# A change to a kernel

A Trainium2 kernel in raw Bass. Each change is traced through the code before it is run; then its result is given, and at the end why.

## The inputs

From the reference program:

~~~python
kernel_name = 'mk_adaln_d1_jaxref_r8_52db2d'
~~~

The reference program's inputs, by name, type and shape:

~~~text
L0_attn_x: float32 [8, 1024, 128]
L0_attn_Wq: float32 [128, 128]
L0_attn_Wk: float32 [128, 128]
L0_attn_Wv: float32 [128, 128]
L0_attn_Wbeta: float32 [128, 16]
L0_attn_b_beta: float32 [16]
L0_attn_Wo: float32 [128, 128]
L0_attn_b_o: float32 [128]
L0_attn_ln_g: float32 [128]
L0_attn_ln_b: float32 [128]
L0_ffn_ln_gamma: float32 [128]
L0_ffn_ln_beta: float32 [128]
L0_ffn_gate_w: float32 [8, 128]
L0_ffn_w1: float32 [8, 256, 128]
L0_ffn_w2: float32 [8, 128, 256]
L0_c: float32 [8, 128]
L0_wmod: float32 [128, 768]
~~~

## The kernel

This version passes the check below. Parts that the changes do not touch are left out, as marked.

~~~python
from contextlib import ExitStack
import concourse.bass as bass
from concourse import mybir
F32 = mybir.dt.float32
F32R = mybir.dt.float32r
U32 = mybir.dt.uint32
ALU = mybir.AluOpType
ACT = mybir.ActivationFunctionType
AX_X = mybir.AxisListType.X
P = 128
TILES = 4
TOK = TILES * P
EPS = 1e-5
GATE_FLOOR = 0.25
EXP_SQUARINGS = 2
SPLIT = (0, 1, 3, 4)
class Group:
    def __init__(self, b, k):
        self.b, self.k = b, k
    def __add__(self, n):
        return Group(self.b, self.k + n)
    def __sub__(self, n):
        return Group(self.b, self.k - n)
    @property
    def slot(self):
        return self.k % 2
    @property
    def number(self):
        return 2 * self.b + self.k
    @property
    def batch(self):
        return self.b + self.k // 2
def exists(group):
    return not isinstance(group.b, int) or group.number >= 0
def nth(group, per, n):
    return (2 * per) * group.b + (per * group.k + n)
def turn(group, by=16):
    return by * group.b + by * (group.k // 2 + 1)
def adaln_moe_kernel(nc, x, cT, wmod, wq, wk, wv, wbeta, b_beta, wo, vectors, gateT,
                     w1T, w2T, out):
    GROUPS = x.shape[0]
    BATCHES = cT.shape[1]
    HEADS = wbeta.shape[1]
    D = P // HEADS
    E = gateT.shape[1]
    assert GROUPS == 2 * BATCHES and E == 8
    with ExitStack() as ctx:
        def sb(name, shape, dt=F32):
            return ctx.enter_context(nc.sbuf_tensor(name, shape, dt))
        def psum(name, shape):
            return ctx.enter_context(nc.psum_tensor(name, shape, F32))
        def sem(name):
            return ctx.enter_context(nc.semaphore(name))
        up_ps = psum("up_ps", [P, 3, TOK])
        down_ps = psum("down_ps", [P, 2, TOK])
        ps0 = psum("ps0", [P, TOK])
        ps1 = psum("ps1", [P, TOK])
        ps2 = psum("ps2", [P, TOK])
        W2_SPLIT = max(SPLIT) + 1
# ... lines 60 to 73 left out
        Q, K, V, BETA, OUT = range(5)
# ... lines 75 to 95 left out
        row_cols = sb("row_cols", [P, BATCHES, 4])
        scale_h = sb("scale_h", [P, BATCHES])
        rows = sb("rows", [P, BATCHES, 4, P])
        SCALE_A, SHIFT_A, SCALE_B, SHIFT_B = range(4)
# ... lines 100 to 105 left out
        ln1_nmr = sb("ln1_nmr", [P, TILES])
        n1_tm = sb("n1_tm", [P, TOK])
        h_cm = sb("h_cm", [P, TOK])
        h_hi = sb("h_hi", [P, TOK], F32R)
        h_lo = sb("h_lo", [P, TOK], F32R)
        beta_tanh = sb("beta_tanh", [P, TOK])
        beta_cm = sb("beta_cm", [P, TOK])
        vsum_cm = sb("vsum_cm", [P, TOK])
        kv_cm = sb("kv_cm", [P, TOK])
        state_cm = sb("state_cm", [P, 2, TOK])
        o_cm = sb("o_cm", [P, TOK])
        o_hi = sb("o_hi", [P, TOK], F32R)
        o_lo = sb("o_lo", [P, TOK], F32R)
        z_cm = sb("z_cm", [P, TOK])
        xb_tm = sb("xb_tm", [P, 2, TOK])
        lnz_bn = sb("lnz_bn", [P, TILES, 6])
        lnz_mv = sb("lnz_mv", [P, TILES, 2])
        lnz_ve = sb("lnz_ve", [P, TILES])
        lnz_r = sb("lnz_r", [P, TILES])
        lnz_neg = sb("lnz_neg", [P, TILES])
        lnz_nmr = sb("lnz_nmr", [P, TILES])
        nz_tm = sb("nz_tm", [P, TOK])
        nza_tm = sb("nza_tm", [P, TOK])
        x2_tm = sb("x2_tm", [P, 4 * TOK])
# ... lines 130 to 177 left out
        consts = sem("consts")
# ... lines 179 to 181 left out
        mods_ps_done = sem("mods_ps_done")
        mod_cols_done = sem("mod_cols_done")
        half_b_beta_done = sem("half_b_beta_done")
        attn_split = sem("attn_split")
# ... lines 186 to 202 left out
        n1_done = sem("n1_done")
        n1_turned = sem("n1_turned")
        h_done = sem("h_done")
        h_hi_done = sem("h_hi_done")
        h_lo_done = sem("h_lo_done")
        beta_ps_done = sem("beta_ps_done")
        v_ps_done = sem("v_ps_done")
        k_ps_done = sem("k_ps_done")
        q_ps_done = sem("q_ps_done")
        beta_tanh_done = sem("beta_tanh_done")
        vsum_done = sem("vsum_done")
        beta_done = sem("beta_done")
        kv_done = sem("kv_done")
        scan_done = sem("scan_done")
        o_done = sem("o_done")
# ... lines 218 to 221 left out
        xb_done = sem("xb_done")
        z_turned = sem("z_turned")
        lnz_bn_done = sem("lnz_bn_done")
        lnz_mv_done = sem("lnz_mv_done")
        lnz_ve_done = sem("lnz_ve_done")
        lnz_r_done = sem("lnz_r_done")
        lnz_neg_done = sem("lnz_neg_done")
        lnz_nmr_done = sem("lnz_nmr_done")
        nz_done = sem("nz_done")
        nza_done = sem("nza_done")
        x2_done = sem("x2_done")
# ... lines 233 to 277 left out
        gated_turned = sem("gated_turned")
        out_done = sem("out_done")
        block = ctx.enter_context(nc.Block())
        def run(engine, slot):
            def step(experts, late, early):
                for s in range(E):
                    slot(s, experts, late, early)
            step(None, None, Group(0, 0))
            step(None, Group(0, 0), Group(0, 1))
            for k in range(2):
                step(Group(0, k), Group(0, k + 1), Group(0, k + 2))
            with engine.Fori(1, BATCHES - 2) as b:
                for k in range(2):
                    step(Group(b, k), Group(b, k + 1), Group(b, k + 2))
            for k in range(2):
                step(Group(BATCHES - 2, k), Group(BATCHES - 2, k + 1), Group(BATCHES - 2, k + 2))
            last = BATCHES - 1
            step(Group(last, 0), Group(last, 1), None)
            step(Group(last, 1), None, None)
        def tile(t):
            return slice(t * P, (t + 1) * P)
        def tiles_of(rows):
            return lambda t: rows[:, tile(t)]
        CHUNKS = 2 * E
        UP_BANK = [0, 1, 2] * 5 + [1]
        def chunk_before(c):
            for back in range(1, CHUNKS):
                if UP_BANK[(c - back) % CHUNKS] == UP_BANK[c]:
                    return (c - back) % CHUNKS, int(c < back)
        split_before = [sum(e < n for e in SPLIT) for n in range(E + 1)]
        NS = len(SPLIT)
        def first_of_all(g):
            return isinstance(g.b, int) and g.number == 0
        def has_next(g):
            return not (isinstance(g.b, int) and g.number + 1 >= GROUPS)
        def row_of(which, g, tiles=None):
            batch = g.batch
            if tiles is None:
                start = batch * (4 * P) + which * P
                flat = rows[:].rearrange("p b w c -> p (b w c)")
                return flat[:, start:start + P] if isinstance(start, int) else flat[:, bass.ds(start, P)]
            at = slice(batch, batch + 1) if isinstance(batch, int) else bass.ds(batch, 1)
            return rows[:, at, which, :].broadcast_to([P, TILES, P])
        def batch_col(cols_of_batches, g):
            batch = g.batch
            return cols_of_batches[:, batch:batch + 1] if isinstance(batch, int) \
                else cols_of_batches[:, bass.ds(batch, 1)]
        def x2_of(g, first=0, width=TOK):
            start = (g.batch % 2) * (2 * TOK) + (g.slot * TOK + first)
            return x2_tm[:, start:start + width] if isinstance(start, int) else x2_tm[:, bass.ds(start, width)]
        def settle(engine):
            engine.nop(nofuse=True)
        def by_tile(rows):
            return rows.rearrange("p (t c) -> p t c", t=TILES)
        def row_bank(b):
            return down_ps[:, b % 2, :]
        def gb_of(g):
            return batch_col(gates[:, 1, :], g)
        @block.sync
        def _(sp):
            def load_x(g):
                if exists(g - 2):
                    sp.wait_ge(n1_done, nth(g - 2, 1, 1))
                    settle(sp)
                    sp.wait_ge(xb_done, nth(g - 2, 1, 1))
                settle(sp)
                sp.dma_start(x_tm[:, g.slot, :], x[g.number]).then_inc(x_loaded[g.slot], 16)
# ... lines 345 to 355 left out
            def slot(s, experts, late, early):
                if s == 1 and early and has_next(early) and not first_of_all(early):
                    load_x(early + 1)
                if s == 0 and experts:
                    sp.wait_ge(comb_em_done, nth(experts, 1, 1))
                    settle(sp)
                    if exists(experts - 1):
                        sp.wait_ge(comb_spread, nth(experts - 1, E, E))
                        settle(sp)
                    sp.dma_start(comb_row[0:1, :], comb_em[:]).then_inc(row_loaded, 16)
                if s == 7 and experts and exists(experts - 1):
                    store(experts - 1)
            def store(g):
                sp.wait_ge(out_done, nth(g, 1, 1))
                settle(sp)
                sp.dma_start(out[g.number], out_tm[:, g.slot, :]).then_inc(stored[g.slot], 16)
# ... lines 372 to 376 left out
        def _(pool):
# ... lines 378 to 387 left out
            def rstd(g, mv, mv_done, ve, ve_done, r, r_done, r_used):
                pool.wait_ge(mv_done, nth(g, 1, 1))
                settle(pool)
                nc.gpsimd.tensor_scalar(ve[:], mv[:, :, 1], 1.0, EPS, ALU.mult, ALU.add).then_inc(ve_done, 1)
                pool.wait_ge(ve_done, nth(g, 1, 1))
                if exists(g - 1):
                    pool.wait_ge(r_used, nth(g - 1, 1, 1))
                nc.gpsimd.tensor_tensor(r[:], ve[:], minus_half[:], ALU.pow).then_inc(r_done, 1)
            def shift(g, mv, neg, neg_done, r, r_done, nmr, nmr_done):
                nc.gpsimd.tensor_scalar(neg[:], mv[:, :, 0], -1.0, 0.0, ALU.mult, ALU.add).then_inc(neg_done, 1)
                pool.wait_ge(neg_done, nth(g, 1, 1))
                settle(pool)
                pool.wait_ge(r_done, nth(g, 1, 1))
                nc.gpsimd.tensor_tensor(nmr[:], neg[:], r[:], ALU.mult).then_inc(nmr_done, 1)
            def ln1_scales(g):
                rstd(g, ln1_mv, ln1_mv_done, ln1_ve, ln1_ve_done, ln1_r, ln1_r_done, n1_done)
                shift(g, ln1_mv, ln1_neg, ln1_neg_done, ln1_r, ln1_r_done, ln1_nmr, ln1_nmr_done)
            def spread(g, e):
                if e == 0:
                    pool.wait_ge(row_loaded, nth(g, 16, 16))
                if e >= 4:
                    pool.wait_ge(scaled_done, nth(g, E, e - 3))
                elif exists(g - 1):
                    pool.wait_ge(scaled_done, nth(g - 1, E, e + 5))
                settle(pool)
                nc.gpsimd.partition_broadcast(comb_cm[:, e % 4, :], comb_row[0:1, e * TOK:(e + 1) * TOK], P)\
                    .then_inc(comb_spread, 1)
            def add_expert(g, e):
                pool.wait_ge(scaled_done, nth(g, E, e + 1))
                if e >= 2:
                    pool.wait_ge(sum_done, nth(g, E - 1, e - 1))
                nc.gpsimd.tensor_tensor(sum_cm[:, g.slot, :], sum_cm[:, g.slot, :], scaled_cm[:, e % 2, :], ALU.add)\
                    .then_inc(sum_done, 1)
            def slot(s, experts, late, early):
                if experts and s == 0 and exists(experts - 1):
                    add_expert(experts - 1, E - 1)
                if late:
                    if s == 0:
                        rstd(late, lnz_mv, lnz_mv_done, lnz_ve, lnz_ve_done, lnz_r, lnz_r_done, nz_done)
                        shift(late, lnz_mv, lnz_neg, lnz_neg_done, lnz_r, lnz_r_done, lnz_nmr, lnz_nmr_done)
                    if s == 2:
                        rstd(late, ln2_mv, ln2_mv_done, ln2_ve, ln2_ve_done, ln2_r, ln2_r_done, n2_done)
                        shift(late, ln2_mv, ln2_neg, ln2_neg_done, ln2_r, ln2_r_done, ln2_nmr, ln2_nmr_done)
                if early and s == 1:
                    pool.wait_ge(h_hi_done, nth(early, 1, 1))
                    if exists(early - 1):
                        pool.wait_ge(q_ps_done, nth(early - 1, 1, 1))
                    nc.gpsimd.tensor_tensor(h_lo[:], h_cm[:], h_hi[:].bitcast(F32), ALU.subtract)\
                        .then_inc(h_lo_done, 1)
                if experts:
                    if s == 0:
                        spread(experts, 0)
                    elif s == 1:
                        spread(experts, 1)
                        spread(experts, 2)
                    elif s < 7:
                        spread(experts, s + 1)
                    if s >= 2:
                        add_expert(experts, s - 1)
                if late and s == 4:
                    rstd(late, ln3_mv, ln3_mv_done, ln3_ve, ln3_ve_done, ln3_r, ln3_r_done, logits_scaled)
                if early:
                    if s == (7 if first_of_all(early) else 5):
                        if first_of_all(early):
                            pool.wait_ge(rows_done, 1)
                        elif first_of_all(early - 2):
                            pool.wait_ge(rows_done, BATCHES)
                        if exists(early - 2):
                            pool.wait_ge(x2_done, nth(early - 2, 1, 1))
                        settle(pool)
                        nc.gpsimd.tensor_tensor(by_tile(xb_tm[:, early.slot, :]), by_tile(x_tm[:, early.slot, :]),
                                                row_of(SHIFT_A, early, TILES), ALU.add).then_inc(xb_done, 1)
                    if s == 5 and first_of_all(early):
                        pool.wait_ge(w2_hi_done, 1)
                        nc.gpsimd.tensor_tensor(w2_lo[:], w2[:, 0:W2_SPLIT], w2_hi[:].bitcast(F32), ALU.subtract)\
                            .then_inc(w2_split, 1)
                    if s == 6 and has_next(early):
                        ln1_scales(early + 1)
            ln1_scales(Group(0, 0))
            run(pool, slot)
            add_expert(Group(BATCHES - 1, 1), E - 1)
        @block.scalar
        def _(act):
            act.dma_start(cols[:, 1:6], vectors).then_inc(s_weights["cols"], 16)
            act.dma_start(cols[:, 0:1], b_beta.rearrange("(h o) -> h o", o=1).broadcast_to([HEADS, D]))\
                .then_inc(s_weights["cols"], 16)
            act.dma_start(gate[:], gateT).then_inc(s_weights["gate"], 16)
            act.wait_ge(consts, 5)
            nc.scalar.activation(table_warm[:], minus_half[:], ACT.Gelu)
            act.wait_ge(s_weights["c"], 16)
            nc.scalar.activation(c_tanh[:], c_sb[:], ACT.Tanh, scale=0.5).then_inc(silu_tanh_done, 1)
            def first_norm(g):
                act.wait_ge(ln1_nmr_done, nth(g, 1, 1))
                if exists(g - 1):
                    act.wait_ge(n1_turned, nth(g - 1, 1, 1))
                normalize(n1_tm, tiles_of(x_tm[:, g.slot, :]), ln1_r, ln1_nmr, n1_done)
            def normalize(dst, src, r, nmr, done):
                for t in range(TILES):
                    ins = nc.scalar.activation(dst[:, tile(t)], src(t), ACT.Identity, scale=r[:, t:t + 1],
                                               bias=nmr[:, t:t + 1])
                ins.then_inc(done, 1)
            def gelu(g, e):
                for f in range(2):
                    c = 2 * e + f
                    act.wait_ge(up_done, nth(g, CHUNKS, c + 1))
                    if f == 0:
                        if e >= 2:
                            act.wait_ge(down_done, nth(g, E, e - 1))
                        elif exists(g - 1):
                            act.wait_ge(down_done, nth(g - 1, E, e + 7))
                    if e in SPLIT:
# ... lines 499 to 502 left out
            def gate_sum(g):
                act.wait_ge(sum_done, nth(g, E - 1, E - 1))
                if exists(g - 1):
                    act.wait_ge(gated_turned, nth(g - 1, 1, 1))
                settle(act)
                nc.scalar.activation(gated_cm[:], sum_cm[:, g.slot, :], ACT.Copy, scale=gb_of(g))\
                    .then_inc(gated_done, 1)
            def copy_rows(b):
                act.wait_ge(rows_ps_done, b + 1)
                nc.scalar.activation(rows[:, b].rearrange("p w c -> p (w c)"), row_bank(b), ACT.Copy)\
                    .then_inc(rows_done, 1)
            def slot(s, experts, late, early):
                if late and first_of_all(late) and s < BATCHES - 1:
                    copy_rows(s + 1)
                if s == 7 and late:
                    act.wait_ge(root_done, nth(late, 1, 1))
                    for n in range(EXP_SQUARINGS):
                        if n:
                            act.wait_ge(squared, nth(late, EXP_SQUARINGS, n))
                        elif exists(late - 1):
                            act.wait_ge(exp_sum_done, nth(late - 1, 1, 1))
                        nc.scalar.activation(powers[:, n + 1], powers[:, n], ACT.Square).then_inc(squared, 1)
                if experts and s == 0:
                    act.wait_ge(comb_turned, nth(experts, 1, 1))
                    if exists(experts - 1):
                        act.wait_ge(row_loaded, nth(experts - 1, 16, 16))
                    nc.scalar.activation(comb_em[:], ps2[0:E * TILES, 0:P], ACT.Copy).then_inc(comb_em_done, 1)
                if experts and s < 7:
                    gelu(experts, s + 1)
                if s == 7 and late:
                    gelu(late, 0)
                if late and s == 1:
                    act.wait_ge(lnz_nmr_done, nth(late, 1, 1))
                    if exists(late - 1):
                        act.wait_ge(nza_done, nth(late - 1, 1, 1))
                    normalize(nz_tm, tiles_of(ps0), lnz_r, lnz_nmr, nz_done)
                if late and s == 3:
                    act.wait_ge(ln2_nmr_done, nth(late, 1, 1))
                    if exists(late - 1):
                        act.wait_ge(n2c_done, nth(late - 1, 1, 1))
                    settle(act)
                    normalize(n2_tm, lambda t: x2_of(late, t * P, P), ln2_r, ln2_nmr, n2_done)
                if early and s == 7 and has_next(early):
                    first_norm(early + 1)
                if s == 5 and experts and exists(experts - 1):
                    gate_sum(experts - 1)
                if early:
                    if s == 0:
                        act.wait_ge(n1_turned, nth(early, 1, 1))
                        if first_of_all(early):
                            act.wait_ge(mod_cols_done, 1)
                        if exists(early - 1):
                            act.wait_ge(z_done, nth(early - 1, 1, 1))
                        settle(act)
                        nc.scalar.activation(h_cm[:], ps1[:], ACT.Identity, scale=batch_col(scale_h[:], early),
                                             bias=batch_col(mods[:, 0, :], early)).then_inc(h_done, 1)
                        act.wait_ge(h_done, nth(early, 1, 1))
                        if exists(early - 1):
                            act.wait_ge(q_ps_done, nth(early - 1, 1, 1))
                        nc.scalar.activation(h_hi[:], h_cm[:], ACT.Copy).then_inc(h_hi_done, 1)
                        if first_of_all(early):
                            act.wait_ge(s_weights["w1"], 16)
                            nc.scalar.activation(w1_hi[:], w1[:], ACT.Copy).then_inc(w1_hi_done, 1)
                    if s == 2:
                        act.wait_ge(beta_ps_done, nth(early, 1, 1))
                        if first_of_all(early):
                            act.wait_ge(half_b_beta_done, 1)
                        if exists(early - 1):
                            act.wait_ge(beta_done, nth(early - 1, 1, 1))
                        nc.scalar.activation(beta_tanh[:], ps1[:], ACT.Tanh, scale=0.5, bias=half_b_beta[:])\
                            .then_inc(beta_tanh_done, 1)
                        act.wait_ge(beta_tanh_done, nth(early, 1, 1))
                        if exists(early - 1):
                            act.wait_ge(scan_done, nth(early - 1, 1, 1))
                        nc.scalar.activation(beta_cm[:], beta_tanh[:], ACT.Identity, scale=0.5, bias=half[:])\
                            .then_inc(beta_done, 1)
                        act.wait_ge(v_ps_done, nth(early, 1, 1))
                        if exists(early - 1):
                            act.wait_ge(kv_done, nth(early - 1, 1, 1))
                        nc.scalar.activation(vsum_cm[:], ps0[:], ACT.Copy).then_inc(vsum_done, 1)
                        if first_of_all(early):
                            act.wait_ge(s_weights["w2"], 16)
                            nc.scalar.activation(w2_hi[:], w2[:, 0:W2_SPLIT], ACT.Copy).then_inc(w2_hi_done, 1)
                    if s == 5:
                        act.wait_ge(o_done, nth(early, 1, 1))
                        if exists(early - 1):
                            act.wait_ge(out_ps_done, nth(early - 1, 1, 1))
                        nc.scalar.activation(o_hi[:], o_cm[:], ACT.Copy).then_inc(o_hi_done, 1)
                        if first_of_all(early):
                            copy_rows(0)
                if late:
                    if s == 4:
                        act.wait_ge(h2_turned, nth(late, 1, 1))
                        if exists(late - 2):
                            act.wait_ge(up_done, nth(late - 2, CHUNKS, CHUNKS))
                        nc.scalar.activation(h2_hi[:, late.slot, :], ps2[:], ACT.Copy).then_inc(h2_hi_done, 1)
                    if s == 6:
                        act.wait_ge(below_done, nth(late, 1, 1))
                        if exists(late - 1):
                            act.wait_ge(root_done, nth(late - 1, 1, 1))
                        nc.scalar.activation(exp_tanh[:], below[:], ACT.Tanh, scale=0.5 / 2 ** EXP_SQUARINGS)\
                            .then_inc(exp_tanh_done, 1)
            first_norm(Group(0, 0))
            run(act, slot)
            gate_sum(Group(BATCHES - 1, 1))
        @block.vector
        def _(dve):
            done = [0]
            def then(ins):
                done[0] += 1
                ins.then_inc(setup_step, 1)
                dve.wait_ge(setup_step, done[0])
            def first_stats(g):
                dve.wait_ge(x_loaded[g.slot], turn(g))
                stats(g, tiles_of(x_tm[:, g.slot, :]), ln1_bn, ln1_bn_done, ln1_mv, ln1_mv_done, ln1_nmr_done)
            def stats(g, src, bn, bn_done, mv, mv_done, mv_used):
                settle(dve)
                for t in range(TILES):
                    ins = nc.vector.bn_stats(bn[:, t, :], src(t))
                ins.then_inc(bn_done, 1)
                dve.wait_ge(bn_done, nth(g, 1, 1))
                if exists(g - 1):
                    dve.wait_ge(mv_used, nth(g - 1, 1, 1))
                settle(dve)
                for t in range(TILES):
                    ins = nc.vector.bn_aggr(mv[:, t, :], bn[:, t, :])
                ins.then_inc(mv_done, 1)
            first_stats(Group(0, 0))
            dve.wait_ge(silu_tanh_done, 1)
            then(nc.vector.tensor_scalar(c_sig[:], c_tanh[:], 0.5, 0.5, ALU.mult, ALU.add))
# ... lines 633 to 635 left out
            def by_head(row):
                return row.rearrange("p (h d) -> p h d", h=HEADS)
            def repeated(row):
                return row.rearrange("p (h o) -> p h o", o=1).broadcast_to([P, HEADS, D])
            dve.wait_ge(s_weights["wbeta"], 16)
            nc.vector.tensor_copy(by_head(attn_w[:, BETA, :]), repeated(wbeta_sb[:]))
            dve.wait_ge(s_weights["wv"], 16)
            nc.vector.tensor_reduce(head_sums[:, 0, :], by_head(wv_sb[:]), AX_X, ALU.add)
            dve.wait_ge(mods_ps_done, 1)
            nc.vector.tensor_copy(mods[:, 0, :], ps0[:, 0:BATCHES])
            nc.vector.tensor_scalar(scale_h[:], ps0[:, BATCHES:2 * BATCHES], 1.0, None, ALU.add)\
                .then_inc(mod_cols_done, 1)
            dve.wait_ge(s_weights["wq"], 16)
            then(nc.vector.tensor_reduce(head_sums[:, 1, :], by_head(wq_sb[:]), AX_X, ALU.add))
# ... lines 650 to 673 left out
            def scale_expert(g, e):
                dve.wait_ge(down_done, nth(g, E, e + 1))
                dve.wait_ge(comb_spread, nth(g, E, e + 1))
                if e == 0:
                    if exists(g - 2):
                        dve.wait_ge(gated_done, nth(g - 2, 1, 1))
                    dst = sum_cm[:, g.slot, :]
                else:
                    if e >= 3:
                        dve.wait_ge(sum_done, nth(g, E - 1, e - 2))
                    elif exists(g - 1):
                        dve.wait_ge(sum_done, nth(g - 1, E - 1, 6 if e == 2 else 7))
                    dst = scaled_cm[:, e % 2, :]
                nc.vector.tensor_tensor(dst, down_ps[:, e % 2, :], comb_cm[:, e % 4, :], ALU.mult)\
                    .then_inc(scaled_done, 1)
            def gelu_low(g, e):
                dve.wait_ge(gelu_done, nth(g, CHUNKS, 2 * e + 2))
                dve.wait_ge(gelu_hi_done, nth(g, 2 * NS, 2 * split_before[e] + 2))
                nc.vector.tensor_tensor(gelu_lo[:, e % 2], gelu_cm[:, e % 2], gelu_hi[:, e % 2].bitcast(F32),
                                        ALU.subtract).then_inc(gelu_lo_done, 1)
            def add_residual(g):
                dve.wait_ge(gated_turned, nth(g, 1, 1))
                if exists(g - 2):
                    dve.wait_ge(stored[g.slot], turn(g - 2))
                nc.vector.tensor_tensor(out_tm[:, g.slot, :], ps0[:], x2_of(g), ALU.add)\
                    .then_inc(out_done, 1)
            def early_work(s, early):
                if s == 4:
                    dve.wait_ge(k_ps_done, nth(early, 1, 1))
                    dve.wait_ge(vsum_done, nth(early, 1, 1))
                    nc.vector.tensor_tensor(kv_cm[:], ps1[:], vsum_cm[:], ALU.mult).then_inc(kv_done, 1)
                    dve.wait_ge(beta_done, nth(early, 1, 1))
                    dve.wait_ge(kv_done, nth(early, 1, 1))
                    if exists(early - 2):
                        dve.wait_ge(o_done, nth(early - 2, 1, 1))
                    start = 0.0 if early.slot == 0 else state_cm[:, 0, TOK - 1:TOK]
                    nc.vector.tensor_tensor_scan(state_cm[:, early.slot, :], beta_cm[:], kv_cm[:], start,
                                                 ALU.mult, ALU.add).then_inc(scan_done, 1)
                    dve.wait_ge(scan_done, nth(early, 1, 1))
                    dve.wait_ge(q_ps_done, nth(early, 1, 1))
                    if exists(early - 1):
                        dve.wait_ge(o_lo_done, nth(early - 1, 1, 1))
                    nc.vector.tensor_tensor(o_cm[:], ps0[:], state_cm[:, early.slot, :], ALU.mult)\
                        .then_inc(o_done, 1)
                if s == 5:
                    dve.wait_ge(o_hi_done, nth(early, 1, 1))
                    nc.vector.tensor_tensor(o_lo[:], o_cm[:], o_hi[:].bitcast(F32), ALU.subtract)\
                        .then_inc(o_lo_done, 1)
                if s == 2 and first_of_all(early):
                    dve.wait_ge(w1_hi_done, 1)
                    nc.vector.tensor_tensor(w1_lo[:], w1[:], w1_hi[:].bitcast(F32), ALU.subtract)\
                        .then_inc(w1_split, 1)
                if s == 7:
                    dve.wait_ge(out_ps_done, nth(early, 1, 1))
                    if exists(early - 1):
                        dve.wait_ge(z_turned, nth(early - 1, 1, 1))
                    nc.vector.scalar_tensor_tensor(out=z_cm[:], in0=ps1[:], scalar=cols[:, 1:2], in1=h_cm[:],
                                                   op0=ALU.add, op1=ALU.add).then_inc(z_done, 1)
                if s == 7 and first_of_all(early):
                    dve.wait_ge(gate_ps_done, 1)
                    then(nc.vector.tensor_tensor(gate_mid[:], gate_gamma[:], ps2[:, 0:E], ALU.subtract))
                    nc.vector.tensor_copy(gate_bias[:], ps2[:, E:2 * E])
                    then(nc.vector.tensor_copy(gate_split_w[:, 0, :], gate_mid[:]))
                    nc.vector.tensor_tensor(gate_split_w[:, 1, :], gate_mid[:], gate_split_w[:, 0, :].bitcast(F32),
                                            ALU.subtract).then_inc(gate_split, 1)
            def late_work(s, late):
                if s == 0:
                    dve.wait_ge(z_turned, nth(late, 1, 1))
                    stats(late, tiles_of(ps0), lnz_bn, lnz_bn_done, lnz_mv, lnz_mv_done, lnz_nmr_done)
                if s == 1:
                    dve.wait_ge(nz_done, nth(late, 1, 1))
                    if not exists(late - 1):
                        dve.wait_ge(rows_done, 1)
                    elif first_of_all(late - 1):
                        dve.wait_ge(rows_done, BATCHES)
                    nc.vector.tensor_tensor(by_tile(nza_tm[:]), by_tile(nz_tm[:]), row_of(SCALE_A, late, TILES),
                                            ALU.mult).then_inc(nza_done, 1)
                    dve.wait_ge(nza_done, nth(late, 1, 1))
                    dve.wait_ge(xb_done, nth(late, 1, 1))
                    nc.vector.tensor_tensor(x2_of(late), nza_tm[:], xb_tm[:, late.slot, :], ALU.add)\
                        .then_inc(x2_done, 1)
                if s == 2:
                    dve.wait_ge(x2_done, nth(late, 1, 1))
                    stats(late, lambda t: x2_of(late, t * P, P), ln2_bn, ln2_bn_done, ln2_mv, ln2_mv_done, ln2_nmr_done)
                if s == 3:
                    dve.wait_ge(n2_done, nth(late, 1, 1))
                    nc.vector.tensor_tensor(by_tile(n2c_tm[:]), by_tile(n2_tm[:]), row_of(SCALE_B, late, TILES),
                                            ALU.mult).then_inc(n2c_done, 1)
                    dve.wait_ge(n2c_done, nth(late, 1, 1))
                    if exists(late - 1):
                        dve.wait_ge(h2_turned, nth(late - 1, 1, 1))
                    nc.vector.tensor_tensor(by_tile(h2_tm[:]), by_tile(n2c_tm[:]), row_of(SHIFT_B, late, TILES),
                                            ALU.add).then_inc(h2_done, 1)
                    dve.wait_ge(h2_done, nth(late, 1, 1))
                    stats(late, tiles_of(h2_tm), ln3_bn, ln3_bn_done, ln3_mv, ln3_mv_done, ln3_ve_done)
                if s == 6:
                    dve.wait_ge(logits_ps_done, nth(late, 1, 1))
                    dve.wait_ge(ln3_r_done, nth(late, 1, 1))
                    nc.vector.tensor_reduce(raw_logits[:], ps2[:, 0:2 * TILES * E]
                                            .rearrange("p (t w e) -> p t e w", w=2, e=E), AX_X, ALU.add)\
                        .then_inc(logits_read, 1)
                    dve.wait_ge(logits_read, nth(late, 1, 1))
# ... lines 776 to 802 left out
                    dve.wait_ge(den_done, nth(late, 1, 1))
                    nc.vector.reciprocal(exp_rec[:], exp_den[:]).then_inc(rec_done, 1)
                    dve.wait_ge(rec_done, nth(late, 1, 1))
                    if exists(late - 1):
                        dve.wait_ge(squared, nth(late - 1, EXP_SQUARINGS, 1))
                    nc.vector.scalar_tensor_tensor(out=powers[:, 0], in0=exp_tanh[:], scalar=1.0, in1=exp_rec[:],
                                                   op0=ALU.add, op1=ALU.mult).then_inc(root_done, 1)
                if s == 7:
                    dve.wait_ge(squared, nth(late, EXP_SQUARINGS, EXP_SQUARINGS))
                    dve.wait_ge(chosen_done, nth(late, 1, 1))
                    nc.vector.tensor_reduce(exp_sum[:], powers[:, EXP_SQUARINGS], AX_X, ALU.add)\
                        .then_inc(exp_sum_done, 1)
                    nc.vector.tensor_tensor(exp_chosen[:], powers[:, EXP_SQUARINGS], chosen[:], ALU.mult)\
                        .then_inc(exp_chosen_done, 1)
                    dve.wait_ge(exp_sum_done, nth(late, 1, 1))
                    nc.vector.reciprocal(exp_sum_rec[:], exp_sum[:]).then_inc(exp_sum_rec_done, 1)
                    dve.wait_ge(exp_sum_rec_done, nth(late, 1, 1))
                    dve.wait_ge(exp_chosen_done, nth(late, 1, 1))
                    if exists(late - 1):
                        dve.wait_ge(comb_turned, nth(late - 1, 1, 1))
                    nc.vector.tensor_tensor(comb_tm[:].rearrange("p e t -> p t e"), exp_chosen[:],
                                            exp_sum_rec[:].rearrange("p (t o) -> p t o", o=1)
                                            .broadcast_to([P, TILES, E]), ALU.mult).then_inc(comb_done, 1)
            def slot(s, experts, late, early):
                if s == (4 if late and first_of_all(late) else 5) and late:
                    dve.wait_ge(h2_hi_done, nth(late, 1, 1))
                    nc.vector.tensor_tensor(h2_lo[:, late.slot, :], ps2[:], h2_hi[:, late.slot, :].bitcast(F32),
                                            ALU.subtract).then_inc(h2_lo_done, 1)
                if experts:
                    if s:
                        scale_expert(experts, s - 1)
                    elif exists(experts - 1):
                        scale_expert(experts - 1, E - 1)
                if early and s == 6 and has_next(early) and not first_of_all(early - 1):
                    first_stats(early + 1)
                if late:
                    late_work(s, late)
                if s == 7 and experts and exists(experts - 1):
                    add_residual(experts - 1)
                if early and s == 6 and first_of_all(early - 1):
                    first_stats(early + 1)
                if early:
                    early_work(s, early)
                if experts and s < 7 and s + 1 in SPLIT:
                    gelu_low(experts, s + 1)
                if late and s == 7 and 0 in SPLIT:
                    gelu_low(late, 0)
            run(dve, slot)
            scale_expert(Group(BATCHES - 1, 1), E - 1)
            add_residual(Group(BATCHES - 1, 1))
        @block.tensor
        def _(pe):
            pe.wait_ge(s_weights["wmod"], 16)
            pe.wait_ge(silu_done, 1)
            for n in range(6):
                ins = nc.tensor.matmul((ps0 if n < 2 else ps2)[:, n * BATCHES:(n + 1) * BATCHES], wmod_sb[:, n * P:(n + 1) * P], silu_c[:],
                                       start=True, stop=True)
                if n in (1, 5):
                    ins.then_inc(mods_ps_done, 1)
            def product(dst, w_hi, w_lo, x_hi, x_lo):
                nc.tensor.matmul(dst, w_hi, x_hi, start=True, stop=False)
                nc.tensor.matmul(dst, w_lo, x_hi, start=False, stop=False)
                return nc.tensor.matmul(dst, w_hi, x_lo, start=False, stop=True)
            def turn_tiles(dst, src):
                for t in range(TILES):
                    ins = nc.tensor.transpose(dst[:, tile(t)], src[:, tile(t)], ident[:])
                return ins
            def project(dst, which, x_hi, x_lo):
                return product(dst, attn_hi[:, which, :], attn_lo[:, which, :], x_hi[:], x_lo[:])
            def up(g, e):
                if e == 0:
                    pe.wait_ge(h2_hi_done, nth(g, 1, 1))
                    pe.wait_ge(h2_lo_done, nth(g, 1, 1))
                for f in range(2):
                    c = 2 * e + f
                    before, back = chunk_before(c)
                    if exists(g - back):
                        pe.wait_ge(gelu_done, nth(g - back, CHUNKS, before + 1))
                    w = slice(c * P, (c + 1) * P)
                    product(up_ps[:, UP_BANK[c], :], w1_hi[:, w], w1_lo[:, w],
                            h2_hi[:, g.slot, :], h2_lo[:, g.slot, :]).then_inc(up_done, 1)
# ... lines 884 to 903 left out
            def turn_gated(g):
                pe.wait_ge(gated_done, nth(g, 1, 1))
                turn_tiles(ps0, gated_cm).then_inc(gated_turned, 1)
            def make_rows(b):
                if b == 0:
                    pe.wait_ge(row_cols_done, 1)
                if b >= 2:
                    pe.wait_ge(rows_done, b - 1)
                for j in range(4):
                    ins = nc.tensor.matmul(row_bank(b)[:, j * P:(j + 1) * P],
                                           row_cols[:, b, j:j + 1].broadcast_to([P, P]), ident[:],
                                           start=True, stop=True)
                ins.then_inc(rows_ps_done, 1)
            def slot(s, experts, late, early):
                if late and first_of_all(late) and s < BATCHES - 1:
                    make_rows(s + 1)
                if experts and s < 7:
                    up(experts, s + 1)
                if s == 0 and experts:
                    pe.wait_ge(comb_done, nth(experts, 1, 1))
                    nc.tensor.transpose(ps2[0:E * TILES, 0:P], comb_tm[:].rearrange("p e t -> p (e t)"), ident[:])\
                        .then_inc(comb_turned, 1)
                if s == 6 and late:
                    if not exists(late - 1):
                        pe.wait_ge(gate_split, 1)
                    pe.wait_ge(h2_lo_done, nth(late, 1, 1))
                    for t in range(TILES):
                        both = ps2[:, 2 * t * E:2 * (t + 1) * E]
                        nc.tensor.matmul(both, h2_hi[:, late.slot, tile(t)],
                                         gate_split_w[:].rearrange("p w e -> p (w e)"), start=True, stop=False)
                        ins = nc.tensor.matmul(both[:, 0:E], h2_lo[:, late.slot, tile(t)], gate_split_w[:, 0, :],
                                               start=False, stop=True)
                    ins.then_inc(logits_ps_done, 1)
                if s == 7 and late:
                    if not exists(late - 1):
                        pe.wait_ge(w1_split, 1)
                    up(late, 0)
                if s == 0 and late:
                    pe.wait_ge(z_done, nth(late, 1, 1))
                    turn_tiles(ps0, z_cm).then_inc(z_turned, 1)
                if s == 0 and early:
                    pe.wait_ge(n1_done, nth(early, 1, 1))
                    if not exists(early - 1):
                        pe.wait_ge(consts, 5)
                    turn_tiles(ps1, n1_tm).then_inc(n1_turned, 1)
                if s == 6:
                    if experts and exists(experts - 1):
                        if early:
                            pe.wait_ge(o_done, nth(early, 1, 1))
                        turn_gated(experts - 1)
                    if early:
                        pe.wait_ge(o_hi_done, nth(early, 1, 1))
                        pe.wait_ge(o_lo_done, nth(early, 1, 1))
                        pe.wait_ge(kv_done, nth(early, 1, 1))
                        project(ps1[:], OUT, o_hi, o_lo).then_inc(out_ps_done, 1)
                if experts:
                    if s == 0 and not exists(experts - 1):
                        pe.wait_ge(w2_split, 1)
                        pe.wait_ge(rows_done, BATCHES)
                    down(experts, s)
                if s == 4 and late:
                    pe.wait_ge(h2_done, nth(late, 1, 1))
                    if exists(late - 1):
                        pe.wait_ge(comb_em_done, nth(late - 1, 1, 1))
                    else:
                        pe.wait_ge(gate_split, 1)
                    turn_tiles(ps2, h2_tm).then_inc(h2_turned, 1)
                if s == 2 and early:
                    if not exists(early - 1):
                        pe.wait_ge(attn_split, 1)
                    pe.wait_ge(h_hi_done, nth(early, 1, 1))
                    pe.wait_ge(h_lo_done, nth(early, 1, 1))
                    project(ps1[:], BETA, h_hi, h_lo).then_inc(beta_ps_done, 1)
                    if late:
                        pe.wait_ge(nz_done, nth(late, 1, 1))
                    project(ps0[:], V, h_hi, h_lo).then_inc(v_ps_done, 1)
                if s == 3 and early:
                    pe.wait_ge(beta_tanh_done, nth(early, 1, 1))
                    project(ps1[:], K, h_hi, h_lo).then_inc(k_ps_done, 1)
                    pe.wait_ge(vsum_done, nth(early, 1, 1))
                    project(ps0[:], Q, h_hi, h_lo).then_inc(q_ps_done, 1)
                    if first_of_all(early):
                        make_rows(0)
                        pe.wait_ge(gate_gamma_done, 1)
                        nc.tensor.matmul(ps2[:, 0:E], mean_w[:], gate_gamma[:], start=True, stop=True)
                        nc.tensor.matmul(ps2[:, E:2 * E], cols[:, 3:4].broadcast_to([P, P]), gate[:],
                                         start=True, stop=True).then_inc(gate_ps_done, 1)
            run(pe, slot)
            turn_gated(Group(BATCHES - 1, 1))
def kernel(**inputs):
    import numpy as np
    import concourse.bacc as bacc
    from concourse import mybir as mb
    from concourse.bass_utils import run_bass_kernel_spmd
    def a(name):
        return np.asarray(inputs["L0_" + name])
    x = a("attn_x")
    B, S, C = x.shape
    groups = B * S // TOK
    E, F, _ = a("ffn_w1").shape
    arrays = {
        "x": x.reshape(groups, TILES, P, C).transpose(0, 2, 1, 3).reshape(groups, P, TOK),
        "cT": a("c").T,
        "wmod": a("wmod"),
        "wq": a("attn_Wq"), "wk": a("attn_Wk"), "wv": a("attn_Wv"), "wbeta": a("attn_Wbeta"),
        "b_beta": a("attn_b_beta"), "wo": a("attn_Wo"),
        "vectors": np.stack([a("attn_b_o"), a("ffn_ln_gamma"), a("ffn_ln_beta"), a("attn_ln_g"), a("attn_ln_b")], 1),
        "gateT": a("ffn_gate_w").T,
        "w1T": a("ffn_w1").transpose(2, 0, 1).reshape(C, E * F),
# ... lines 1013 to 1016 left out
    args = [nc.dram_tensor("in_" + n, v.shape, mb.dt.from_np(v.dtype), kind="ExternalInput").ap()
            for n, v in arrays.items()]
    out = nc.dram_tensor("out", (groups, P, TOK), mb.dt.float32, kind="ExternalOutput").ap()
# ... lines 1020 to 1024 left out
~~~

## The check

Each version is built for the chip and then run in the instruction-level simulator with its race detector on. The run must end, and the outputs must be finite and agree with the reference within bounds. A version can fail by a data race, a semaphore race, a deadlock, NaN or inf, wrong values, a read of memory that it has not written, or a refusal by the build. The simulator fills memory that was never written with NaN and refuses most reads of bytes that still belong to an earlier tile.

## Change 1, to the kernel above

~~~diff
--- before.py
+++ after.py
@@ -447,6 +447,8 @@
                 if late and s == 4:
                     rstd(late, ln3_mv, ln3_mv_done, ln3_ve, ln3_ve_done, ln3_r, ln3_r_done, logits_scaled)
                 if early:
+                    if s == 4 and has_next(early):
+                        ln1_scales(early + 1)
                     if s == (7 if first_of_all(early) else 5):
                         if first_of_all(early):
                             pool.wait_ge(rows_done, 1)
@@ -461,8 +463,6 @@
                         pool.wait_ge(w2_hi_done, 1)
                         nc.gpsimd.tensor_tensor(w2_lo[:], w2[:, 0:W2_SPLIT], w2_hi[:].bitcast(F32), ALU.subtract)\
                             .then_inc(w2_split, 1)
-                    if s == 6 and has_next(early):
-                        ln1_scales(early + 1)
             ln1_scales(Group(0, 0))
             run(pool, slot)
             add_expert(Group(BATCHES - 1, 1), E - 1)
@@ -535,14 +535,14 @@
                     act.wait_ge(lnz_nmr_done, nth(late, 1, 1))
                     if exists(late - 1):
                         act.wait_ge(nza_done, nth(late - 1, 1, 1))
-                    normalize(nz_tm, tiles_of(ps0), lnz_r, lnz_nmr, nz_done)
+                    normalize(nz_tm, tiles_of(ps1), lnz_r, lnz_nmr, nz_done)
                 if late and s == 3:
                     act.wait_ge(ln2_nmr_done, nth(late, 1, 1))
                     if exists(late - 1):
                         act.wait_ge(n2c_done, nth(late - 1, 1, 1))
                     settle(act)
                     normalize(n2_tm, lambda t: x2_of(late, t * P, P), ln2_r, ln2_nmr, n2_done)
-                if early and s == 7 and has_next(early):
+                if early and s == 6 and has_next(early):
                     first_norm(early + 1)
                 if s == 5 and experts and exists(experts - 1):
                     gate_sum(experts - 1)
@@ -554,7 +554,7 @@
                         if exists(early - 1):
                             act.wait_ge(z_done, nth(early - 1, 1, 1))
                         settle(act)
-                        nc.scalar.activation(h_cm[:], ps1[:], ACT.Identity, scale=batch_col(scale_h[:], early),
+                        nc.scalar.activation(h_cm[:], ps0[:], ACT.Identity, scale=batch_col(scale_h[:], early),
                                              bias=batch_col(mods[:, 0, :], early)).then_inc(h_done, 1)
                         act.wait_ge(h_done, nth(early, 1, 1))
                         if exists(early - 1):
@@ -564,6 +564,10 @@
                             act.wait_ge(s_weights["w1"], 16)
                             nc.scalar.activation(w1_hi[:], w1[:], ACT.Copy).then_inc(w1_hi_done, 1)
                     if s == 2:
+                        act.wait_ge(v_ps_done, nth(early, 1, 1))
+                        if exists(early - 1):
+                            act.wait_ge(kv_done, nth(early - 1, 1, 1))
+                        nc.scalar.activation(vsum_cm[:], ps0[:], ACT.Copy).then_inc(vsum_done, 1)
                         act.wait_ge(beta_ps_done, nth(early, 1, 1))
                         if first_of_all(early):
                             act.wait_ge(half_b_beta_done, 1)
@@ -576,10 +580,6 @@
                             act.wait_ge(scan_done, nth(early - 1, 1, 1))
                         nc.scalar.activation(beta_cm[:], beta_tanh[:], ACT.Identity, scale=0.5, bias=half[:])\
                             .then_inc(beta_done, 1)
-                        act.wait_ge(v_ps_done, nth(early, 1, 1))
-                        if exists(early - 1):
-                            act.wait_ge(kv_done, nth(early - 1, 1, 1))
-                        nc.scalar.activation(vsum_cm[:], ps0[:], ACT.Copy).then_inc(vsum_done, 1)
                         if first_of_all(early):
                             act.wait_ge(s_weights["w2"], 16)
                             nc.scalar.activation(w2_hi[:], w2[:, 0:W2_SPLIT], ACT.Copy).then_inc(w2_hi_done, 1)
@@ -739,7 +739,7 @@
             def late_work(s, late):
                 if s == 0:
                     dve.wait_ge(z_turned, nth(late, 1, 1))
-                    stats(late, tiles_of(ps0), lnz_bn, lnz_bn_done, lnz_mv, lnz_mv_done, lnz_nmr_done)
+                    stats(late, tiles_of(ps1), lnz_bn, lnz_bn_done, lnz_mv, lnz_mv_done, lnz_nmr_done)
                 if s == 1:
                     dve.wait_ge(nz_done, nth(late, 1, 1))
                     if not exists(late - 1):
@@ -833,16 +833,14 @@
                         scale_expert(experts, s - 1)
                     elif exists(experts - 1):
                         scale_expert(experts - 1, E - 1)
-                if early and s == 6 and has_next(early) and not first_of_all(early - 1):
+                if early and s == 3 and has_next(early):
                     first_stats(early + 1)
                 if late:
                     late_work(s, late)
+                if early:
+                    early_work(s, early)
                 if s == 7 and experts and exists(experts - 1):
                     add_residual(experts - 1)
-                if early and s == 6 and first_of_all(early - 1):
-                    first_stats(early + 1)
-                if early:
-                    early_work(s, early)
                 if experts and s < 7 and s + 1 in SPLIT:
                     gelu_low(experts, s + 1)
                 if late and s == 7 and 0 in SPLIT:
@@ -940,12 +938,15 @@
                     up(late, 0)
                 if s == 0 and late:
                     pe.wait_ge(z_done, nth(late, 1, 1))
-                    turn_tiles(ps0, z_cm).then_inc(z_turned, 1)
+                    turn_tiles(ps1, z_cm).then_inc(z_turned, 1)
                 if s == 0 and early:
                     pe.wait_ge(n1_done, nth(early, 1, 1))
                     if not exists(early - 1):
                         pe.wait_ge(consts, 5)
-                    turn_tiles(ps1, n1_tm).then_inc(n1_turned, 1)
+                        pe.wait_ge(mod_cols_done, 1)
+                    if experts and exists(experts - 2):
+                        pe.wait_ge(out_done, nth(experts - 2, 1, 1))
+                    turn_tiles(ps0, n1_tm).then_inc(n1_turned, 1)
                 if s == 6:
                     if experts and exists(experts - 1):
                         if early:
@@ -973,10 +974,10 @@
                         pe.wait_ge(attn_split, 1)
                     pe.wait_ge(h_hi_done, nth(early, 1, 1))
                     pe.wait_ge(h_lo_done, nth(early, 1, 1))
-                    project(ps1[:], BETA, h_hi, h_lo).then_inc(beta_ps_done, 1)
+                    project(ps0[:], V, h_hi, h_lo).then_inc(v_ps_done, 1)
                     if late:
                         pe.wait_ge(nz_done, nth(late, 1, 1))
-                    project(ps0[:], V, h_hi, h_lo).then_inc(v_ps_done, 1)
+                    project(ps1[:], BETA, h_hi, h_lo).then_inc(beta_ps_done, 1)
                 if s == 3 and early:
                     pe.wait_ge(beta_tanh_done, nth(early, 1, 1))
                     project(ps1[:], K, h_hi, h_lo).then_inc(k_ps_done, 1)
~~~

### Trace

1. Hunks in order.
 - Pool: `ln1_scales(early + 1)` moves from s == 6 to s == 4. It touches ln1_ve, ln1_r, ln1_neg and ln1_nmr.
 - ACT: `normalize(nz_tm, ...)` reads ps1 instead of ps0.
 - ACT: `first_norm(early + 1)` moves from s == 7 to s == 6 (n1_tm, n1_done).
 - ACT: h_cm is made from ps0 instead of ps1.
 - ACT s == 2: the vsum copy (ps0) goes before the beta tanh (ps1).
 - DVE: lnz stats read ps1.
 - DVE: `first_stats(early + 1)` moves to s == 3 for every group, and `early_work` goes before `add_residual`.
 - PE s == 0: z is turned into ps1 and n1 into ps0, with new waits on mod_cols_done and on out_done for experts - 2.
 - PE s == 2: V into ps0 goes first, then the nz_done wait, then BETA into ps1.

2. Pool and the LN1 chain. Does `ln1_scales(early + 1)` at s == 4 get its inputs? `rstd` waits ln1_mv_done, which `first_stats(early + 1)` increments at DVE s == 3. Its `r_used` wait is n1_done for early, incremented by ACT in the previous step (or in the prelude for group 0). In step 0: DVE s == 3 makes mv for group 1, Pool s == 4 makes r and nmr, ACT s == 6 makes n1. Ahead of it in Pool slot 4 stands the ln3 `rstd`, which needs DVE's late s == 3 work, and that needs ACT's s == 3 `n2_done`. None of these needs ACT slot 6, so no cycle forms. The overwrite of ln1_mv is held by `dve.wait_ge(mv_used, ...)` on ln1_nmr_done of the previous group.

3. x loads for the earlier stats. Can DVE at s == 3 wait for a load that itself waits for DVE? SP issues `load_x(early + 1)` at s == 1, after n1_done and xb_done of early - 1.
 - Step 0: group 1 has no load in the slot loop, because of `not first_of_all(early)`. The passing code also has stats for group 1 in step 0, so that load precedes the loop, in the partly omitted SP lines.
 - Step 1: group 2 needs xb_done for group 0, which Pool does at s == 7 of step 0 after `rows_done` 1. ACT gives that in `copy_rows(0)` at s == 5 of step 0, and PE feeds it at s == 3. All of these come before DVE's step 1, s == 3, wait. The old special placement for this group is gone, but only the time of waiting changes.
 - Middle step, early = 6: loading group 7 needs xb_done for 5, made at s == 5 of the previous step.
 SP's earlier blocks are `store(experts - 1)` (out_done at DVE s == 7 of the previous step) and the comb_row load (comb_em_done at ACT s == 0, comb_spread of the previous group). None needs DVE slot 3 of the same step. The last early group fails `has_next`, so no stats, scales or norm follow it.

4. `first_norm` at s == 6 overwrites n1_tm. Is the old n1 still being turned? `act.wait_ge(n1_turned, nth(g - 1, 1, 1))` covers PE's transposes from s == 0. x_tm reaches ACT through x_loaded, DVE mv, Pool nmr, `ln1_nmr_done`: the chain closes.

5. ps0 through a step, starting with n1. Who last touched ps0 before `turn_tiles(ps0, n1_tm)`?
 - Step 0: setup matmuls n < 2 write it and DVE reads it for mods and scale_h. The increment of mod_cols_done sits on the second read, and the Trainium skill's PSUM page states the VectorE queue is strict FIFO, so both reads are behind it. `pe.wait_ge(mod_cols_done, 1)` is new and closes this. DVE gets there from mods_ps_done, which PE has already issued, so PE is not waiting on itself.
 - Step 1 and the step with experts 0: ps0 last held Q, read for o_cm. PE waited o_hi_done and o_lo_done at s == 6 of the previous step, and both follow o_done.
 - Experts 1: the previous step has experts 0, whose experts - 1 does not exist, so nothing was gated into ps0. The Q reasoning applies again.
 - Loop at b = 1, k = 0: experts is 2. The previous step, with experts 1, turned gated group 0 into ps0, and `add_residual` read it. The new wait is out_done for experts - 2 = 0, value 2*1 + (0 - 2 + 1) = 1: exactly that read. At k = 1 the value is 2.

6. The rest of ps0. ACT's h_cm read is behind n1_turned. V overwrites after `h_hi_done`, and ACT starts h_hi only after `h_done`. Q overwrites V after `vsum_done`. The gated transpose overwrites Q after `o_done(early)`. With no early, step (last, 0) turns group GROUPS - 3 into ps0, whose previous reader is `add_residual` for GROUPS - 4 at the preceding s == 7. The gated_done wait comes from sum_done 7, from the last scaled_done, which DVE issues at the next s == 0, after that residual in FIFO order. The same chain covers step (last, 1) and the tail turn.

7. ps1 through a step. `turn_tiles(ps1, z_cm)` follows `z_done(late)`, and that DVE instruction is the read of the OUT product from ps1. lnz stats and then nz read the turned z; nz waits lnz_nmr_done, which follows the stats. BETA overwrites only after `if late: pe.wait_ge(nz_done, ...)`. Without late, in step 0, nothing else had ps1. K follows beta_tanh_done, and OUT follows kv_done. Do two engines ever meet in one bank, which the Trainium skill's PSUM page warns raises PSUM_COLLISION even for two reads? DVE's lnz read and ACT's nz read are ordered by the semaphore chain, and ACT's h_cm is now in the other bank, ps0. No overlap in either bank.

8. ACT and PE order at s == 2. V is issued first and its consumer is first on ACT, so vsum cannot block behind a missing V. PE then waits nz_done, which ACT gave at s == 1. K needs the tanh, and Q needs vsum, already done. DVE s == 4 wants both k_ps_done and vsum_done. No circular wait.

9. DVE s == 7 reversed. `early_work` waits out_ps_done (PE s == 6) and z_turned for early - 1 (PE s == 0). `add_residual` waits gated_turned, which PE issues before OUT in that slot. z_done no longer implies that the residual is read. What leaned on that? The old z transpose into ps0 did; z now goes to ps1, and the ps0 writer has the explicit out_done wait. x2_tm is written and read for the residual on DVE itself; sum_cm's reuse is held by gated_done and out_tm's by `stored`.

10. Can the out_done wait on PE hang? It sits at s == 0 after the comb transpose, which frees comb_turned. DVE's previous s == 7 needs ACT's squared, PE's gated_turned and out_ps_done, comb_turned for late - 1 (issued at s == 0 of that step), and a store issued two steps before that step. Nothing after the PE wait feeds these. The bodies of `down`, part of `gelu` and part of the late work are left out; the diff does not edit them.

11. Operands stay legal: ps0 and ps1 are equal [P, TOK] fp32 banks, ACT and DVE may read them, and Pool touches neither. No allocation grows. Semaphore values stay one increment per group.

12. The riskiest new access is the n1 transpose into ps0 while the previous gated result may still be read. `pe.wait_ge(out_done, nth(experts - 2, 1, 1))` closes it with the right group on every trip, and mod_cols_done closes the first trip. The forecast is a pass, with slight doubt left for the omitted lines.

Verdict before the run: it passes the check (chance of passing: 88 in 100).

### Result

The version passed the check.

## Why change 1 passed

A near version failed with a data race:

~~~text
PsumBankConflict: PSUM bank conflict (core 0): PE WRITE(ps0) and the earlier DVE READ(ps0) both use PSUM bank 5, partitions 0-31, and nothing orders them: the earlier instruction is DVE instruction #15 and engine PE is only synchronized with DVE instructions through #10.
Prior Instruction I-2097 : DVE TensorScalarPtr out=[dt.float32@scale_h_set:[[8, 128], [1, 8]]] in=[dt.float32@ps0_set+8:[[512, 128], [1, 8]], 1] op0=AluOpType.add reverse0=False op1=AluOpType.bypass reverse1=False apply_transpose=False is_tensor_scalar_addr=False is_scalar_tensor_tensor=False is_tensor_tensor_scan=False negate_second_output=False  update:S[mod_cols_done]++1
[cut]
~~~

From that version to this one:

~~~diff
--- before.py
+++ after.py
@@ -944,4 +944,5 @@
                     if not exists(early - 1):
                         pe.wait_ge(consts, 5)
+                        pe.wait_ge(mod_cols_done, 1)
                     if experts and exists(experts - 2):
                         pe.wait_ge(out_done, nth(experts - 2, 1, 1))
~~~

The change swaps the banks of the n1 and z transposes: `turn_tiles(ps0, n1_tm)` is now PE's first write to ps0 after the setup products. DVE reads those products twice, into `mods` and then, by `nc.vector.tensor_scalar(scale_h[:], ps0[:, BATCHES:2 * BATCHES], ...)`, into scale_h, whose instruction carries `.then_inc(mod_cols_done, 1)`. For the first group, `pe.wait_ge(n1_done, ...)` reaches DVE only through the LN1 statistics, which precede these reads on the queue, and `consts` adds nothing that covers them.

The near version lacks only `pe.wait_ge(mod_cols_done, 1)`. Its message names a PE write of ps0 against the DVE read into scale_h, the instruction that updates mod_cols_done, with PE synchronized with DVE only through #10 while the read is #15. The transpose is the likely writer; the printed part does not show the PE instruction. The rule comes from the message and from the PSUM page of the Trainium skill: two engines on one bank and quadrant must be ordered.

In later steps the earlier reader of ps0 is `o_cm` or `add_residual`. `o_hi_done` and `o_lo_done` cover the first, and the added wait on `out_done` for `experts - 2` covers the second.

On a chip. No chip run of this version is shown, and a pass in the simulator leaves that open.

The trace in hindsight. The forecast was right. Step 5 decided it: it placed the setup reads before the first n1 transpose and closed them with `mod_cols_done`, the very line that the near version lacks. Its count for b = 1, k = 0 holds: 2*1 + (0 - 2 + 1) = 1, the residual of group 0.

Step 6 is right in "from the last scaled_done, which DVE issues at the next s == 0". For group GROUPS - 3, expert E - 1 is scaled at s == 0 of step (last, 0), after the residual of GROUPS - 4, so the order stands; but `experts and exists(experts - 2)` sits under `if s == 0 and early`, so there the chain carries it without the `out_done` wait.

The pass settles, for the simulator, the doubt over omitted lines.

To carry over. When a change moves a PE write to another PSUM bank, list that bank's last reader on the first trip, setup code included, and find the wait that puts PE behind that very instruction.
